# A change to a kernel

A Trainium2 kernel in raw Bass. Each change is traced through the code before it is run; then its result is given, and at the end why.

## The inputs

From the reference program:

~~~python
kernel_name = 'mk_sandwich_d1_jaxref_r8_4e29d8'
~~~

The reference program's inputs, by name, type and shape:

~~~text
L0_attn_x: float32 [16, 512, 128]
L0_attn_ln_w: float32 [4, 128]
L0_attn_ln_b: float32 [4, 128]
L0_attn_log_dt: float32 [4, 128]
L0_attn_A_re_log: float32 [4, 128, 32]
L0_attn_A_im: float32 [4, 128, 32]
L0_attn_C_re: float32 [4, 128, 32]
L0_attn_C_im: float32 [4, 128, 32]
L0_attn_D_skip: float32 [4, 128]
L0_attn_W_out: float32 [4, 256, 128]
L0_attn_b_out: float32 [4, 256]
L0_ffn_w1: float32 [8, 512, 128]
L0_ffn_w2: float32 [8, 128, 256]
L0_ffn_router_w: float32 [8, 128]
~~~

## The kernel

This version passes the check below. Parts that the changes do not touch are left out, as marked.

~~~python
import concourse.bass as bass
from concourse import mybir
from contextlib import ExitStack
P = 128
NL, H, N = 4, 128, 32
B, L = 16, 512
J = L // P
TILES = J * B
CHUNK = 16
CHUNKS = TILES // CHUNK
QUADS = TILES // 4
E, I = 8, 256
XT = 2 * CHUNK + E
NA, NB = 16, 32
GROUP = 8
GROUPS = H // GROUP
SLOTS = 4
KPAD = 128
KROW = KPAD + L
EPS = 1e-5
F32 = mybir.dt.float32
F16 = mybir.dt.float16
# ... lines 23 to 25 left out
ALU = mybir.AluOpType
ACT = mybir.ActivationFunctionType
AX = mybir.AxisListType
TWO_PI = 6.283185307179586
TWO_PI_HI = 6.28125
TWO_PI_LO = TWO_PI - TWO_PI_HI
Z_SCALE = 1024.0
K_SCALE = 8192.0
ROUND = 12582912.0
PI = 3.1415925
class Steps:
    def __init__(self, eng, sem, base=0):
        self.eng, self.sem, self.base, self.n = eng, sem, base, 0
    def done(self, ins):
        ins.then_inc(self.sem, 1)
        self.n += 1
    def after(self):
        self.eng.wait_ge(self.sem, self.base + self.n)
def n_at(n):
    return n if isinstance(n, int) else XT // 2
def tile_steps(eng, step):
    for n in range(6):
        step(n, n % 4, n // 4)
    with eng.Fori(0, (XT - 10) // 4) as i:
        for k in range(4):
            n = 6 + k
            step(i * 4 + n, n % 4, i + n // 4)
    for n in range(6 + (XT - 10) // 4 * 4, XT + 2):
        step(n, n % 4, n // 4)
def build(nc, x, a_re_log, a_im, c_re, c_im, log_dt, d_skip, ln_w, ln_b, w_out, b_out, b_rows, w1, w2, router, out):
    kd = nc.dram_tensor("kernels_dram", [NL, H, KROW, 2], F16)
    z_sorted = [nc.dram_tensor(f"z_sorted{c}", [XT * P, H], F32) for c in range(CHUNKS)]
    y_sorted = [nc.dram_tensor(f"y_sorted{c}", [XT * P, H], F32) for c in range(CHUNKS)]
    ctx = ExitStack()
    with ctx:
        def sb(name, shape):
            return ctx.enter_context(nc.sbuf_tensor(name, shape, F32))
        def sem(name):
            return ctx.enter_context(nc.semaphore(name))
        bank = [ctx.enter_context(nc.psum_tensor(f"bank{i}", [P, 512], F32)) for i in range(8)]
        hres = sb("hres", [P, TILES, H])
        zbuf = sb("zbuf", [P, TILES * H])
        ybuf = sb("ybuf", [P, TILES, H])
# ... lines 69 to 73 left out
        ln_tmp = sb("ln_tmp", [P, CHUNK, H])
# ... lines 75 to 83 left out
        ident = sb("ident", [P, P])
# ... lines 85 to 95 left out
        glu_work = sb("glu_work", [P, 4, 2, 512])
# ... lines 97 to 107 left out
        def big(buf, at, n):
            return buf[:, at:at + H * n].rearrange("p (h n) -> p h n", h=H)
# ... lines 110 to 126 left out
        at = [0]
        def part(n, *dims):
            piece = toep_flat[:, at[0]:at[0] + n]
            at[0] += n
            return piece
        w1_sb = part(E * 2 * I).rearrange("p (e n) -> p e n", e=E)
        w2_sb = part(E * 2 * H).rearrange("p (e c n) -> p e c n", e=E, c=2)
        route = part(12 * CHUNK * E).rearrange("p (k t e) -> p k t e", k=12, e=E)
        z2T = part(1024).rearrange("p (s n) -> p s n", s=2)
        x_tile = part(4 * H).rearrange("p (s n) -> p s n", s=4)
        xT = part(2 * P).rearrange("p (s n) -> p s n", s=2)
        gate_act = part(2 * I).rearrange("p (s n) -> p s n", s=2)
        inner = part(2 * I).rearrange("p (s n) -> p s n", s=2)
        innerT = part(2 * I).rearrange("p (s n) -> p s n", s=2)
        y_tile = part(4 * H).rearrange("p (s n) -> p s n", s=4)
        slot = part(2 * TILES).bitcast(U32).rearrange("p (k t) -> p k t", k=2)
        weight = part(2 * TILES).rearrange("p (k t) -> p k t", k=2)
# ... lines 144 to 182 left out
        s_glu, s_back, s_hadd = sem("glu_done"), sem("back_done"), sem("h_added")
        s_x2, s_z2, s_z2T, s_z2sb = sem("x_reloaded"), sem("z2_ready"), sem("z2T_psum"), sem("z2T_ready")
        s_logits, s_lread, s_rexp, s_mask = sem("logits"), sem("logits_read"), sem("router_exp"), sem("mask_ready")
        s_prefix, s_slots, s_mc = sem("prefix_psum"), sem("slots_ready"), sem("moe_const")
        s_fill, s_ew = sem("sorted_zeroed"), sem("expert_weights")
        s_scat = [sem(f"scattered{c}") for c in range(CHUNKS)]
        s_gath = [sem(f"gathered{c}") for c in range(CHUNKS)]
        s_xt = [sem(f"x_tile_loaded{k}") for k in range(4)]
        s_yt = [sem(f"expert_y_stored{k}") for k in range(4)]
        s_xT, s_xTsb, s_hid, s_silu, s_inner = (sem("xT_psum"), sem("xT_ready"), sem("hidden_psum"),
                                                sem("silu_done"), sem("inner_ready"))
        s_iT, s_iTsb, s_yps, s_yout = (sem("innerT_psum"), sem("innerT_ready"), sem("expert_y_psum"), sem("expert_y_ready"))
        s_res, s_out = sem("result_ready"), sem("out_stored")
        block = ctx.enter_context(nc.Block())
        @block.sync
        def _(sp):
            sp.dma_start(par[:, 0, :], a_re_log).then_inc(s_par, 16)
            for layer in range(NL):
                sp.dma_start(par[layer * N:(layer + 1) * N, 1, :],
                             bass.AP(log_dt.tensor, layer * H, [[0, N], [1, H]])).then_inc(s_par, 16)
            for k, row_of in ((5, ln_w), (6, ln_b), (7, d_skip)):
                for layer in range(NL):
                    sp.dma_start(par[layer * N:(layer + 1) * N, k, :],
                                 bass.AP(row_of.tensor, layer * H, [[0, N], [1, H]])).then_inc(s_scale, 16)
            sp.dma_start(par[:, 2, :], a_im).then_inc(s_par, 16)
            sp.dma_start(par[:, 3, :], c_re).then_inc(s_par, 16)
            sp.dma_start(par[:, 4, :], c_im).then_inc(s_par, 16)
            sp.dma_start(hres[:, :, :], x).then_inc(s_x, 16)
            sp.dma_start(lnw[:, 0:NL, :], bass.AP(ln_w.tensor, 0, [[0, P], [H, NL], [1, H]])).then_inc(s_wts, 16)
            sp.dma_start(lnb[:, 0:NL, :], bass.AP(ln_b.tensor, 0, [[0, P], [H, NL], [1, H]])).then_inc(s_wts, 16)
            sp.dma_start(wo[:, :, :], w_out).then_inc(s_wts, 16)
            sp.dma_start(bo[:, :, :], b_out).then_inc(s_wts, 16)
            sp.dma_start(router_sb[:, :], router).then_inc(s_wts, 16)
            sp.wait_ge(s_const, 1)
            sp.dma_start(kd[:, :, 0:KPAD, :].rearrange("l h k i -> h l (k i)"),
                         zeros.bitcast(F16)).then_inc(s_kz, 16)
            for c in range(CHUNKS):
                sp.dma_start(z_sorted[c][:, :].rearrange("(p n k) h -> p n (k h)", p=P, k=4),
                             ln_tmp[:, 0:4, :].rearrange("p a h -> p (a h)").unsqueeze(1)
                             .to_broadcast([P, XT // 4, 4 * H])).then_inc(s_fill, 16)
            sp.wait_ge(s_ksb, 2 + H // 16)
            sp.dma_start(b_row, b_rows[:, 0, :].rearrange("(o l) h -> o l h", o=1)).then_inc(s_brow, 16)
            for layer in range(NL):
# ... lines 226 to 236 left out
                        sp.dma_start(toep16[:, s].rearrange("p g l k -> p g (l k)"), src).then_inc(s_toep[s], 16)
            sp.wait_ge(s_yT, NL * TILES // 4)
            sp.dma_start(ybuf[:, :, :], x).then_inc(s_x2, 16)
            sp.dma_start(w1_sb, w1).then_inc(s_ew, 16)
            sp.dma_start(w2_sb, w2).then_inc(s_ew, 16)
            def load(c, n, k):
                sp.dma_start(x_tile[:, k, :], z_sorted[c][bass.ds(n * P, P), :]).then_inc(s_xt[k], 16)
            def store(c, n, k):
                sp.wait_ge(s_yout, n + (c * XT + 1))
                sp.dma_start(y_sorted[c][bass.ds(n * P, P), :], y_tile[:, k, :]).then_inc(s_yt[k], 16)
            for c in range(CHUNKS):
                if c == 0:
                    sp.wait_ge(s_scat[0], 16 * 2 * CHUNK)
                    for k in range(4):
                        load(0, k, k)
                with sp.Fori(0, XT // 4 - 1) as i:
                    for k in range(4):
                        store(c, i * 4 + k, k)
                        load(c, i * 4 + (4 + k), k)
                for k in range(4):
                    store(c, XT - 4 + k, k)
                    if c + 1 < CHUNKS:
                        if k == 0:
                            sp.wait_ge(s_scat[c + 1], 16 * 2 * CHUNK)
                        load(c + 1, k, k)
            for c in range(CHUNKS):
                sp.wait_ge(s_res, c + 1)
                sp.dma_start(out[:, c * CHUNK:(c + 1) * CHUNK, :], hres[:, c * CHUNK:(c + 1) * CHUNK, :]).then_inc(s_out, 16)
            sp.wait_ge(s_out, 16 * CHUNKS)
        @block.gpsimd
        def _(pool):
            nc.gpsimd.memset(ln_tmp[:, 0:4, :], 0.0).then_inc(s_const, 1)
            nc.gpsimd.iota(iota[:, 0:NB], pattern=[[1, NB]], base=0, channel_multiplier=0,
                           allow_small_or_imprecise_dtypes=True).then_inc(s_iota, 1)
            nc.gpsimd.iota(iota[:, NB:NB + NA], pattern=[[NB, NA]], base=0, channel_multiplier=0,
                           allow_small_or_imprecise_dtypes=True).then_inc(s_iota, 1)
            nc.gpsimd.memset(ident[:, :], 0.0).then_inc(s_sel, 1)
            nc.gpsimd.memset(d_sel[:, :, :], 0.0).then_inc(s_sel, 1)
            nc.gpsimd.memset(neg_half[:, :], -0.5).then_inc(s_sel, 1)
            nc.gpsimd.memset(half_pi[:, :], TWO_PI / 4).then_inc(s_iota, 1)
            nc.gpsimd.memset(lnw[:, NL, :], Z_SCALE).then_inc(s_sel, 1)
            nc.gpsimd.memset(same_layer, 0.0).then_inc(s_same0, 1)
            pool.wait_ge(s_same0, 1)
            for layer in range(NL):
                rows = slice(layer * N, (layer + 1) * N)
                nc.gpsimd.memset(same_layer[rows, rows], 1.0).then_inc(s_same, 1)
            pool.wait_ge(s_same, NL)
            nc.gpsimd.memset(lnb[:, NL, :], 0.0).then_inc(s_sel, 1)
            pool.wait_ge(s_sel, 5)
            nc.gpsimd.affine_select(out=ident[:, :], in_=ident[:, :], compare_op=ALU.not_equal, fill=1.0,
                                    base=0, pattern=[[-1, P]], channel_multiplier=1).then_inc(s_sel, 1)
# ... lines 288 to 297 left out
            def root(i):
                pool.wait_ge(s_var, i + 1)
                nc.gpsimd.tensor_tensor(rstd[:, :], var[:, :], neg_half[:, :], ALU.pow).then_inc(s_rstd, 1)
            def weigh(i, w):
                pool.wait_ge(s_norm, (i + 1) * CHUNK)
                nc.gpsimd.tensor_tensor(ln_tmp[:, :, :], ln_tmp[:, :, :],
                                        w.to_broadcast([P, CHUNK, H]), ALU.mult).then_inc(s_wmul, 1)
            for c in range(CHUNKS):
                root(2 * c)
                root(2 * c + 1)
                if c == 0:
                    pool.wait_ge(s_lnw, 2)
                weigh(c, lnw[:, 0:1, :])
            with pool.Fori(0, NL) as layer:
                for c in range(CHUNKS):
                    root(2 * CHUNKS + layer * CHUNKS + c)
                    if c == 0:
                        pool.wait_ge(s_lnw_cur, layer + 1)
                    weigh(CHUNKS + layer * CHUNKS + c, lnw_cur[:, :, :])
            pool.wait_ge(s_conv, SLOTS + NL * GROUPS)
            nc.gpsimd.iota(rank, pattern=[[-1, E]], base=E, channel_multiplier=0,
                           allow_small_or_imprecise_dtypes=True).then_inc(s_mc, 1)
            nc.gpsimd.iota(tile_no, pattern=[[1, XT]], base=0, channel_multiplier=0,
                           allow_small_or_imprecise_dtypes=True).then_inc(s_mc, 1)
            nc.gpsimd.memset(ones8, 1.0).then_inc(s_mc, 1)
            nc.gpsimd.memset(all_ones, 1.0).then_inc(s_mc, 1)
            pool.wait_ge(s_mc, 4)
            nc.gpsimd.affine_select(out=below, in_=all_ones, compare_op=ALU.is_gt, fill=0.0,
                                    base=0, pattern=[[1, P]], channel_multiplier=-1).then_inc(s_mc, 1)
            done = 2 * CHUNKS + NL * CHUNKS
            def scatter(c):
                pool.wait_ge(s_slots, c + 1)
                if c == 0:
                    pool.wait_ge(s_fill, 16 * CHUNKS)
                for k in range(2):
                    for t in range(c * CHUNK, (c + 1) * CHUNK):
                        nc.gpsimd.indirect_dma_start(
                            out=z_sorted[c][:, :], out_offset=bass.IndirectOffsetOnAxis(ap=slot[:, k, t:t + 1], axis=0),
                            in_=ybuf[:, t, :], in_offset=None).then_inc(s_scat[c], 16)
            def gather(c):
                for k in range(4):
                    pool.wait_ge(s_yt[k], 16 * (c + 1) * (XT // 4))
                for k in range(2):
                    for t in range(CHUNK):
                        nc.gpsimd.indirect_dma_start(
                            out=y_of[c][:, k, t, :], out_offset=None, in_=y_sorted[c][:, :],
                            in_offset=bass.IndirectOffsetOnAxis(ap=slot[:, k, c * CHUNK + t:c * CHUNK + t + 1], axis=0)
                        ).then_inc(s_gath[c], 16)
# ... lines 346 to 349 left out
            scatter(1)
            root(done + 3)
            scatter(2)
            scatter(3)
            for c in range(CHUNKS):
                if c == 2:
                    pool.wait_ge(s_scat[2], 16 * 2 * CHUNK)
                    pool.wait_ge(s_scat[3], 16 * 2 * CHUNK)
                gather(c)
            for c in range(CHUNKS):
                root(done + CHUNKS + c)
        @block.scalar
        def _(act):
            A = nc.scalar.activation
# ... lines 364 to 366 left out
            act.wait_ge(s_small, 1)
            A(sm[:, 3, :], sm[:, 1, :], ACT.Tanh, scale=0.5).then_inc(s_exp1, 1)
            act.wait_ge(s_pmag, 1)
            A(p_mag, p_mag, ACT.Exp).then_inc(s_pmag_done, 1)
# ... lines 371 to 375 left out
            A(sm[:, 5, :], sm[:, 4, :], ACT.Sin).then_inc(s_e2, 1)
            A(sm[:, 6, :], sm[:, 4, :], ACT.Sin, scale=0.5).then_inc(s_e2, 1)
            A(sm[:, 7, :], sm[:, 4, :], ACT.Abs).then_inc(s_act, 1)
            A(p_sin, p_ang, ACT.Sin).then_inc(s_ptrig, 1)
            act.wait_ge(s_ptrig, 1)
            A(p_ang, p_ang, ACT.Abs).then_inc(s_act, 1)
            act.wait_ge(s_act, 2)
            A(sm[:, 8, :], sm[:, 7, :], ACT.Sin, bias=half_pi[:, 0:1], scale=-1.0).then_inc(s_e2, 1)
            A(p_cnt, p_ang, ACT.Sin, bias=half_pi[:, 0:1], scale=-1.0).then_inc(s_ptrig, 1)
            act.wait_ge(s_qcyc, 2)
# ... lines 386 to 408 left out
            def normalize(i, tiles):
                act.wait_ge(s_norm_in, i + 1)
                for k in range(CHUNK):
                    A(ln_tmp[:, k, :], tiles(k), ACT.Identity, scale=rstd[:, k:k + 1],
                      bias=shift[:, k:k + 1]).then_inc(s_norm, 1)
            def high_part(i, c):
                act.wait_ge(s_zf, i + 1)
                A(z_conv[:, :, 0, c * CHUNK:(c + 1) * CHUNK].rearrange("p h t -> p t h"), ln_tmp[:, :, :],
                  ACT.Copy).then_inc(s_z1, 1)
# ... lines 418 to 420 left out
            with act.Fori(0, NL) as layer:
# ... lines 422 to 425 left out
                A(bu_cur[:, :], b_row[:, bass.ds(layer, 1), :].rearrange("p a n -> p (a n)"), ACT.Copy,
                  scale=0.5).then_inc(s_wo, 1)
                A(bo_cur[:, :], bo_half[:, bass.ds(layer, 1), :].rearrange("p a n -> p (a n)"), ACT.Copy).then_inc(s_bo, 1)
                A(unscale_cur[:, :], unscale[:, bass.ds(layer, 1)], ACT.Copy).then_inc(s_bo, 1)
                A(lnw_cur[:, :, :], lnw[:, bass.ds(layer + 1, 1), :], ACT.Copy).then_inc(s_lnw_cur, 1)
                act.wait_ge(s_bo, (layer + 1) * 2)
                def gelu(q):
                    act.wait_ge(s_yT, layer * QUADS + q + 1)
                    ap = bank[q % 2][:, :]
                    back = bass.AP(ap.tensor, ap.offset + P - 1, [list(ap.ap[0]), [P, 4], [-1, P]])
                    A(g_act[:, q % 2, :, :], back, ACT.Gelu_apprx_tanh, scale=unscale_cur[:, 0:1]).then_inc(s_gelu, 1)
                def tanh(q):
                    act.wait_ge(s_w, layer * QUADS + q + 1)
                    act.wait_ge(s_glu, layer * QUADS + q + 1)
                    A(g_tanh[:, q % 2, :], bank[4 + q % 2][:, :], ACT.Tanh, scale=0.5,
                      bias=bo_cur[:, 1:2]).then_inc(s_glu_in, 1)
# ... lines 442 to 449 left out
                    c, k = divmod(q - 9, 4)
                    if k == 0 and 0 <= c < CHUNKS:
                        high_part(CHUNKS + layer * CHUNKS + c, c)
            for c in range(CHUNKS):
                for q in range(c * 4, c * 4 + 4):
                    act.wait_ge(s_z2T, q + 1)
                    A(z2T[:, q % 2, :], bank[q % 2][:, :], ACT.Copy).then_inc(s_z2sb, 1)
                act.wait_ge(s_lread, c + 1)
                A(route[:, 1], route[:, 0], ACT.Exp).then_inc(s_rexp, 1)
            def xT_copy(n, k):
                act.wait_ge(s_xT, n + 1)
                A(xT[:, k % 2, :], bank[k % 2][:, 0:P], ACT.Copy).then_inc(s_xTsb, 1)
            def silu(n, k):
                act.wait_ge(s_hid, n + 1)
                A(gate_act[:, k % 2, :], bank[2 + k % 2][:, 0:I], ACT.Silu).then_inc(s_silu, 1)
            def step(first, n, k, d4):
                if n_at(n) < XT - 1:
                    xT_copy(first + n + 1, k + 1)
                if n_at(n) < XT:
                    silu(first + n, k)
                if n_at(n) >= 2:
                    m = (k - 2) % 4
                    act.wait_ge(s_yps, first + n - 1)
                    rounds = first // 4 + (d4 if k >= 2 else d4 - 1)
                    if not (isinstance(rounds, int) and rounds < 1):
                        act.wait_ge(s_yt[m], rounds * 16)
                    A(y_tile[:, m, :], bank[6 + m % 2][:, 0:H], ACT.Copy).then_inc(s_yout, 1)
            for c in range(CHUNKS):
                first = c * XT
                xT_copy(first, 0)
                tile_steps(act, lambda n, k, d4: step(first, n, k, d4))
        @block.tensor
        def _(pe):
            MM = nc.tensor.matmul
            pe.wait_ge(s_same, NL)
            pe.wait_ge(s_bound_in, 1)
            MM(bank[2][:, 0:H], same_layer, sm[:, 0, :], start=True, stop=True).then_inc(s_bound, 1)
            pe.wait_ge(s_pw, 1)
            nc.tensor.transpose(bank[3][:, 0:P], sm[:, 0, :], ident[:, :]).then_inc(s_pwT, 1)
            pe.wait_ge(s_sel, 7)
            pe.sem_inc(s_kps, 2)
# ... lines 491 to 508 left out
            with pe.Fori(0, NL) as layer:
# ... lines 510 to 523 left out
                def forward(q):
                    for t in range(4):
                        last = nc.tensor.transpose(bank[q % 2][:, t * P:(t + 1) * P], ybuf[:, q * 4 + t, :], ident[:, :])
                    last.then_inc(s_yT, 1)
                def weights(q):
                    pe.wait_ge(s_gelu, layer * QUADS + q + 1)
                    pe.wait_ge(s_glu, layer * QUADS + q + 1)
                    g = g_act[:, q % 2, :, :].rearrange("p a t -> p (a t)")
                    MM(bank[4 + q % 2][:, :], wo_cur[:, H:2 * H], g, start=True, stop=True)
                    MM(bank[2 + q % 2][:, :], wo_cur[:, 0:H], g, start=True, stop=False)
                    MM(bank[2 + q % 2][:, :], bu_cur[:, :], ones[:, :], start=False, stop=True).then_inc(s_w, 1)
                def backward(q):
                    pe.wait_ge(s_glu, 2 + layer * QUADS + q + 1)
                    pe.wait_ge(s_hadd, layer * QUADS + q + 1)
                    for t in range(4):
                        last = nc.tensor.transpose(bank[6 + q % 2][:, t * P:(t + 1) * P],
                                                   g_out[:, q % 2, t * P:(t + 1) * P], ident[:, :])
                    last.then_inc(s_back, 1)
                forward(0)
                for q in range(QUADS + 2):
# ... lines 544 to 546 left out
                        weights(q)
                    if q >= 2:
                        backward(q - 2)
            pe.wait_ge(s_mc, 5)
            for c in range(CHUNKS):
                pe.wait_ge(s_z2, c + 1)
                for q in range(c * 4, c * 4 + 5):
                    if q < c * 4 + 4:
                        if q >= 2:
                            pe.wait_ge(s_z2sb, q - 1)
                        for t in range(4):
                            last = nc.tensor.transpose(bank[q % 2][:, t * P:(t + 1) * P], ybuf[:, q * 4 + t, :], ident[:, :])
                        last.then_inc(s_z2T, 1)
                    if q > c * 4:
                        pe.wait_ge(s_z2sb, q)
                        if q == c * 4 + 1 and c > 0:
                            pe.wait_ge(s_lread, c)
                        for t in range(4):
                            at_t = ((q - 1) % 4 * 4 + t) * E
                            last = MM(bank[6][:, at_t:at_t + E], z2T[:, (q - 1) % 2, t * P:(t + 1) * P], router_sb[:, :],
                                      start=True, stop=True)
                last.then_inc(s_logits, 1)
                pe.wait_ge(s_mask, c + 1)
                if c > 0:
# ... lines 571 to 576 left out
                for t in range(CHUNK):
                    last = MM(bank[7][:, CHUNK * E:CHUNK * E + E], all_ones, mask[:, t, :],
                              start=(t == 0), stop=(t == CHUNK - 1))
                last.then_inc(s_prefix, 1)
            pe.wait_ge(s_ew, 32)
            pe.wait_ge(s_slots, CHUNKS)
            def transpose_in(n, k, rounds):
                pe.wait_ge(s_xt[k % 4], rounds * 16)
                nc.tensor.transpose(bank[k % 2][:, 0:P], x_tile[:, k % 4, :], ident[:, :]).then_inc(s_xT, 1)
            def step(c, n, k, d4):
                first = c * XT
                if n_at(n) < XT - 1:
                    transpose_in(first + n + 1, (k + 1) % 4, first // 4 + d4 + (1 if k < 3 else 2))
                if n_at(n) < XT:
                    e = pe.value_load(owner[0:1, c, bass.ds(n, 1)], min_val=0, max_val=E - 1)
                    pe.wait_ge(s_xTsb, first + n + 1)
                    MM(bank[2 + k % 2][:, :], xT[:, k % 2, :], w1_sb[:, bass.ds(e, 1), :].rearrange("p a n -> p (a n)"),
                       start=True, stop=True).then_inc(s_hid, 1)
                if 1 <= n_at(n) < XT + 1:
                    m = (k - 1) % 2
                    pe.wait_ge(s_inner, first + n)
                    for half in range(2):
                        last = nc.tensor.transpose(bank[4 + m][:, half * P:(half + 1) * P],
                                                   inner[:, m, half * P:(half + 1) * P], ident[:, :])
                    last.then_inc(s_iT, 1)
                if n_at(n) >= 2:
                    e = pe.value_load(owner[0:1, c, bass.ds(n - 2, 1)], min_val=0, max_val=E - 1)
                    m = k % 2
                    pe.wait_ge(s_iTsb, first + n - 1)
                    if not (isinstance(first + n, int) and first + n < 4):
                        pe.wait_ge(s_yout, first + n - 3)
                    for half in range(2):
                        last = MM(bank[6 + m][:, 0:H], innerT[:, m, half * P:(half + 1) * P],
                                  w2_sb[:, bass.ds(e, 1), half, :].rearrange("p a n -> p (a n)"),
                                  start=(half == 0), stop=(half == 1))
                    last.then_inc(s_yps, 1)
            for c in range(CHUNKS):
                transpose_in(c * XT, 0, c * XT // 4 + 1)
                tile_steps(pe, lambda n, k, d4: step(c, n, k, d4))
        @block.vector
        def _(dve):
            V = nc.vector
            TT, STT, TS = V.tensor_tensor, V.scalar_tensor_tensor, V.tensor_scalar
# ... lines 620 to 622 left out
            st = Steps(dve, s_dve)
            def turns(ang, cnt, after_count=None):
                st.done(TS(cnt, ang, 1.0 / TWO_PI, ROUND, ALU.mult, ALU.add))
                st.after()
                st.done(TS(cnt, cnt, ROUND, None, ALU.subtract))
                st.after()
                st.done(STT(ang, cnt, -TWO_PI_HI, ang, ALU.mult, ALU.add))
                st.after()
                st.done(STT(ang, cnt, -TWO_PI_LO, ang, ALU.mult, ALU.add))
                st.after()
                if after_count is not None:
                    dve.sem_inc(after_count, 1)
                return TS(ang, ang, PI, -PI, ALU.min, ALU.max)
            def over(v, n):
                return v.unsqueeze(2).to_broadcast([P, H, n])
# ... lines 638 to 690 left out
            def magnitude(out, a):
                return TS(out.bitcast(U32), a.bitcast(U32), 0x7FFFFFFF, None, ALU.bitwise_and)
            def power(out, a):
                return TS(out.bitcast(U32), a.bitcast(U32), 0x7F800000, None, ALU.bitwise_and)
# ... lines 695 to 780 left out
            def prepare(sp, i, chunk_no):
                dve.wait_ge(s_rstd, chunk_no + 1)
                STT(shift[:, :], mean[:, :], -1.0, rstd[:, :], ALU.mult, ALU.mult).then_inc(s_norm_in, 1)
            def bias(i, which):
                dve.wait_ge(s_wmul, i + 1)
                TT(ln_tmp[:, :, :], ln_tmp[:, :, :], lnb[:, which, :].to_broadcast([P, CHUNK, H]),
                   ALU.add).then_inc(s_zf, 1)
            def low_part(i, c):
                dve.wait_ge(s_z1, i + 1)
                hi, lo = (z_conv[:, :, k, c * CHUNK:(c + 1) * CHUNK].rearrange("p h t -> p t h") for k in range(2))
                TT(lo, ln_tmp[:, :, :], hi, ALU.subtract).then_inc(s_z, 1)
            def row(buf, t):
                return buf[:, bass.ds(t, 1), :].rearrange("p a h -> p (a h)")
# ... lines 794 to 811 left out
            LAYER_STEPS = CHUNKS * 22
# ... lines 813 to 822 left out
                def glu(q):
                    dve.wait_ge(s_glu_in, layer * QUADS + q + 1)
                    STT(g_out[:, q % 2, :], g_tanh[:, q % 2, :], 1.0, bank[2 + q % 2][:, :],
                        ALU.add, ALU.mult).then_inc(s_glu, 1)
                def residual(q):
                    dve.wait_ge(s_back, layer * QUADS + q + 1)
                    h4 = hres[:, q * 4:(q + 1) * 4, :].rearrange("p t h -> p (t h)")
                    TT(h4, bank[6 + q % 2][:, :], h4, ALU.add).then_inc(s_hadd, 1)
                    dve.wait_ge(s_hadd, 2 + layer * QUADS + q + 1)
                    for k in range(4):
                        sp.done(V.bn_stats(stats[:, (q % 4) * 4 + k, :], hres[:, q * 4 + k, :]))
# ... lines 834 to 854 left out
            for c in range(CHUNKS):
# ... lines 856 to 864 left out
                for k in range(CHUNK):
                    last = TS(ybuf[:, c * CHUNK + k, :], hres[:, c * CHUNK + k, :], mean[:, k:k + 1], rstd[:, k:k + 1],
                              ALU.subtract, ALU.mult)
                    if k < CHUNK - 1:
                        st.done(last)
                last.then_inc(s_z2, 1)
                R = [route[:, k] for k in range(12)]
                one = [route[:, k, :, 0:1] for k in range(12)]
                def wide(v):
                    return v.to_broadcast([P, CHUNK, E])
                if c == 0:
                    dve.wait_ge(s_mc, 5)
                dve.wait_ge(s_logits, c + 1)
                gates = bank[6][:, 0:CHUNK * E].rearrange("p (t e) -> p t e", e=E)
                st.done(V.tensor_reduce(one[2], gates, AX.X, ALU.max))
                st.after()
                TT(R[0], gates, wide(one[2]), ALU.subtract).then_inc(s_lread, 1)
                dve.wait_ge(s_rexp, c + 1)
                st.done(V.tensor_reduce(one[3], R[1], AX.X, ALU.add))
# ... lines 884 to 902 left out
                        st.after()
                        left = R[6]
                TT(mask, R[10], R[11], ALU.add).then_inc(s_mask, 1)
                for k in range(2):
                    st.done(TT(R[8 + k], R[10 + k], R[5], ALU.mult))
                st.after()
                for k in range(2):
# ... lines 910 to 935 left out
                    st.done(V.tensor_reduce(slot_f[:, k, :].unsqueeze(2), R[2 + k], AX.X, ALU.add))
                st.after()
                V.tensor_copy(slot[:, :, tiles], slot_f[:, :, :]).then_inc(s_slots, 1)
            def step(first, n, k):
                if n_at(n) < XT:
                    dve.wait_ge(s_silu, first + n + 1)
                    TT(inner[:, k % 2, :], bank[2 + k % 2][:, I:2 * I], gate_act[:, k % 2, :], ALU.mult).then_inc(s_inner, 1)
                if 1 <= n_at(n) < XT + 1:
                    m = (k - 1) % 2
                    dve.wait_ge(s_iT, first + n)
                    V.tensor_copy(innerT[:, m, :], bank[4 + m][:, 0:I]).then_inc(s_iTsb, 1)
            for c in range(CHUNKS):
                tile_steps(dve, lambda n, k, d4: step(c * XT, n, k))
            for c in range(CHUNKS):
                dve.wait_ge(s_gath[c], 16 * 2 * CHUNK)
                y1, y2 = y_of[c][:, 0], y_of[c][:, 1]
# ... lines 952 to 964 left out
                tiles = slice(c * CHUNK, (c + 1) * CHUNK)
                TT(hres[:, tiles, :], y1, hres[:, tiles, :], ALU.add).then_inc(s_res, 1)
_NAMES = ("x", "a_re_log", "a_im", "c_re", "c_im", "log_dt", "d_skip", "ln_w", "ln_b", "w_out", "b_out", "b_rows",
          "w1", "w2", "router")
def kernel(**inputs):
# ... lines 970 to 983 left out
    for name, a in zip(_NAMES, laid):
        a = np.ascontiguousarray(a)
        arrays[f"in_{name}"] = a
        args.append(nc.dram_tensor(f"in_{name}", a.shape, mybir.dt.from_np(a.dtype), kind="ExternalInput").ap())
    args.append(nc.dram_tensor("out_0", (P, TILES, H), F32, kind="ExternalOutput").ap())
# ... lines 989 to 993 left out
~~~

## The check

Each version is built for the chip and then run in the instruction-level simulator with its race detector on. The run must end, and the outputs must be finite and agree with the reference within bounds. A version can fail by a data race, a semaphore race, a deadlock, NaN or inf, wrong values, a read of memory that it has not written, or a refusal by the build. The simulator fills memory that was never written with NaN and refuses most reads of bytes that still belong to an earlier tile.

## Change 1, to the kernel above

~~~diff
--- before.py
+++ after.py
@@ -11,6 +11,7 @@
 QUADS = TILES // 4
 E, I = 8, 256
 XT = 2 * CHUNK + E
+RING = 8
 NA, NB = 16, 32
 GROUP = 8
 GROUPS = H // GROUP
@@ -31,6 +32,8 @@
 TWO_PI_LO = TWO_PI - TWO_PI_HI
 Z_SCALE = 1024.0
 K_SCALE = 8192.0
+W_SCALE = 256.0
+I_SCALE = 16.0
 ROUND = 12582912.0
 PI = 3.1415925
 class Steps:
@@ -44,17 +47,18 @@
 def n_at(n):
     return n if isinstance(n, int) else XT // 2
 def tile_steps(eng, step):
+    def straight(n):
+        step(n, n % RING, lambda o, d: (n + o) // d)
     for n in range(6):
-        step(n, n % 4, n // 4)
-    with eng.Fori(0, (XT - 10) // 4) as i:
-        for k in range(4):
-            n = 6 + k
-            step(i * 4 + n, n % 4, i + n // 4)
-    for n in range(6 + (XT - 10) // 4 * 4, XT + 2):
-        step(n, n % 4, n // 4)
+        straight(n)
+    with eng.Fori(0, (XT - 10) // RING) as i:
+        for n in range(6, 6 + RING):
+            step(i * RING + n, n % RING, lambda o, d, n=n: i * (RING // d) + (n + o) // d)
+    for n in range(6 + (XT - 10) // RING * RING, XT + 2):
+        straight(n)
 def build(nc, x, a_re_log, a_im, c_re, c_im, log_dt, d_skip, ln_w, ln_b, w_out, b_out, b_rows, w1, w2, router, out):
     kd = nc.dram_tensor("kernels_dram", [NL, H, KROW, 2], F16)
-    z_sorted = [nc.dram_tensor(f"z_sorted{c}", [XT * P, H], F32) for c in range(CHUNKS)]
+    z_sorted = [nc.dram_tensor(f"z_sorted{c}", [XT * P, 2 * H], F16) for c in range(CHUNKS)]
     y_sorted = [nc.dram_tensor(f"y_sorted{c}", [XT * P, H], F32) for c in range(CHUNKS)]
     ctx = ExitStack()
     with ctx:
@@ -129,15 +133,21 @@
             piece = toep_flat[:, at[0]:at[0] + n]
             at[0] += n
             return piece
-        w1_sb = part(E * 2 * I).rearrange("p (e n) -> p e n", e=E)
-        w2_sb = part(E * 2 * H).rearrange("p (e c n) -> p e c n", e=E, c=2)
+        w1_stage = glu_work[:].rearrange("p a b n -> p (a b n)").rearrange("p (e n) -> p e n", e=E)
+        w2_stage = glu_work[:, 0:2].rearrange("p a b n -> p (a b n)").rearrange("p (e n) -> p e n", e=E)
+        w1_16 = part(E * 2 * I).bitcast(F16).rearrange("p (k e n) -> p k e n", k=2, e=E)
+        w2_16 = part(E * 2 * H).bitcast(F16).rearrange("p (k e n) -> p k e n", k=2, e=E)
+        z_pair = [part(CHUNK * H)] + [ybuf[:, c * CHUNK:(c + 1) * CHUNK, :].rearrange("p t h -> p (t h)")
+                                      for c in range(CHUNKS - 1)]
+        z_pair = [z.bitcast(F16).rearrange("p (t k h) -> p t k h", k=2, h=H) for z in z_pair]
+        ident16 = part(P // 2).bitcast(F16)
         route = part(12 * CHUNK * E).rearrange("p (k t e) -> p k t e", k=12, e=E)
         z2T = part(1024).rearrange("p (s n) -> p s n", s=2)
-        x_tile = part(4 * H).rearrange("p (s n) -> p s n", s=4)
-        xT = part(2 * P).rearrange("p (s n) -> p s n", s=2)
+        x_tile = part(RING * H).bitcast(F16).rearrange("p (s n) -> p s n", s=RING)
+        xT = part(2 * P).bitcast(F16).rearrange("p (s n) -> p s n", s=2)
         gate_act = part(2 * I).rearrange("p (s n) -> p s n", s=2)
         inner = part(2 * I).rearrange("p (s n) -> p s n", s=2)
-        innerT = part(2 * I).rearrange("p (s n) -> p s n", s=2)
+        inner16 = part(4 * I).bitcast(F16).rearrange("p (s k n) -> p s k n", s=4, k=2)
         y_tile = part(4 * H).rearrange("p (s n) -> p s n", s=4)
         slot = part(2 * TILES).bitcast(U32).rearrange("p (k t) -> p k t", k=2)
         weight = part(2 * TILES).rearrange("p (k t) -> p k t", k=2)
@@ -187,11 +197,12 @@
         s_fill, s_ew = sem("sorted_zeroed"), sem("expert_weights")
         s_scat = [sem(f"scattered{c}") for c in range(CHUNKS)]
         s_gath = [sem(f"gathered{c}") for c in range(CHUNKS)]
-        s_xt = [sem(f"x_tile_loaded{k}") for k in range(4)]
+        s_xt = [sem(f"x_tile_loaded{k}") for k in range(RING)]
+        s_id16, s_whi, s_wlo, s_zhi, s_zlo = sem("ident16_ready"), sem("weights_high"), sem("weights_low"), sem("z_pair_high"), sem("z_pair_low")
         s_yt = [sem(f"expert_y_stored{k}") for k in range(4)]
         s_xT, s_xTsb, s_hid, s_silu, s_inner = (sem("xT_psum"), sem("xT_ready"), sem("hidden_psum"),
                                                 sem("silu_done"), sem("inner_ready"))
-        s_iT, s_iTsb, s_yps, s_yout = (sem("innerT_psum"), sem("innerT_ready"), sem("expert_y_psum"), sem("expert_y_ready"))
+        s_ihi, s_ilo, s_yps, s_yout = (sem("inner_high"), sem("inner_low"), sem("expert_y_psum"), sem("expert_y_ready"))
         s_res, s_out = sem("result_ready"), sem("out_stored")
         block = ctx.enter_context(nc.Block())
         @block.sync
@@ -218,8 +229,8 @@
                          zeros.bitcast(F16)).then_inc(s_kz, 16)
             for c in range(CHUNKS):
                 sp.dma_start(z_sorted[c][:, :].rearrange("(p n k) h -> p n (k h)", p=P, k=4),
-                             ln_tmp[:, 0:4, :].rearrange("p a h -> p (a h)").unsqueeze(1)
-                             .to_broadcast([P, XT // 4, 4 * H])).then_inc(s_fill, 16)
+                             ln_tmp[:, 0:4, :].rearrange("p a h -> p (a h)").bitcast(F16).unsqueeze(1)
+                             .to_broadcast([P, XT // 4, 8 * H])).then_inc(s_fill, 16)
             sp.wait_ge(s_ksb, 2 + H // 16)
             sp.dma_start(b_row, b_rows[:, 0, :].rearrange("(o l) h -> o l h", o=1)).then_inc(s_brow, 16)
             for layer in range(NL):
@@ -237,28 +248,33 @@
                         sp.dma_start(toep16[:, s].rearrange("p g l k -> p g (l k)"), src).then_inc(s_toep[s], 16)
             sp.wait_ge(s_yT, NL * TILES // 4)
             sp.dma_start(ybuf[:, :, :], x).then_inc(s_x2, 16)
-            sp.dma_start(w1_sb, w1).then_inc(s_ew, 16)
-            sp.dma_start(w2_sb, w2).then_inc(s_ew, 16)
-            def load(c, n, k):
+            sp.wait_ge(s_back, NL * QUADS)
+            sp.dma_start(w1_stage, w1).then_inc(s_ew, 16)
+            sp.wait_ge(s_wlo, 1)
+            sp.dma_start(w2_stage, w2.rearrange("p e c n -> p e (c n)")).then_inc(s_ew, 16)
+            def load(c, n, k, transposed):
+                if transposed is not None:
+                    sp.wait_ge(s_xT, transposed)
                 sp.dma_start(x_tile[:, k, :], z_sorted[c][bass.ds(n * P, P), :]).then_inc(s_xt[k], 16)
             def store(c, n, k):
                 sp.wait_ge(s_yout, n + (c * XT + 1))
-                sp.dma_start(y_sorted[c][bass.ds(n * P, P), :], y_tile[:, k, :]).then_inc(s_yt[k], 16)
+                sp.dma_start(y_sorted[c][bass.ds(n * P, P), :], y_tile[:, k % 4, :]).then_inc(s_yt[k % 4], 16)
             for c in range(CHUNKS):
                 if c == 0:
                     sp.wait_ge(s_scat[0], 16 * 2 * CHUNK)
-                    for k in range(4):
-                        load(0, k, k)
-                with sp.Fori(0, XT // 4 - 1) as i:
-                    for k in range(4):
-                        store(c, i * 4 + k, k)
-                        load(c, i * 4 + (4 + k), k)
-                for k in range(4):
-                    store(c, XT - 4 + k, k)
+                    for k in range(RING):
+                        load(0, k, k, None)
+                with sp.Fori(0, XT // RING - 1) as i:
+                    for k in range(RING):
+                        load(c, i * RING + (RING + k), k, i * RING + (c * XT + k + 1))
+                        store(c, i * RING + k, k)
+                for k in range(RING):
+                    n = XT - RING + k
                     if c + 1 < CHUNKS:
                         if k == 0:
                             sp.wait_ge(s_scat[c + 1], 16 * 2 * CHUNK)
-                        load(c + 1, k, k)
+                        load(c + 1, k, k, c * XT + n + 1)
+                    store(c, n, k)
             for c in range(CHUNKS):
                 sp.wait_ge(s_res, c + 1)
                 sp.dma_start(out[:, c * CHUNK:(c + 1) * CHUNK, :], hres[:, c * CHUNK:(c + 1) * CHUNK, :]).then_inc(s_out, 16)
@@ -327,13 +343,14 @@
             done = 2 * CHUNKS + NL * CHUNKS
             def scatter(c):
                 pool.wait_ge(s_slots, c + 1)
+                pool.wait_ge(s_zlo, c + 1)
                 if c == 0:
                     pool.wait_ge(s_fill, 16 * CHUNKS)
                 for k in range(2):
                     for t in range(c * CHUNK, (c + 1) * CHUNK):
                         nc.gpsimd.indirect_dma_start(
                             out=z_sorted[c][:, :], out_offset=bass.IndirectOffsetOnAxis(ap=slot[:, k, t:t + 1], axis=0),
-                            in_=ybuf[:, t, :], in_offset=None).then_inc(s_scat[c], 16)
+                            in_=z_pair[c][:, t - c * CHUNK, :, :].rearrange("p k h -> p (k h)"), in_offset=None).then_inc(s_scat[c], 16)
             def gather(c):
                 for k in range(4):
                     pool.wait_ge(s_yt[k], 16 * (c + 1) * (XT // 4))
@@ -350,12 +367,14 @@
             scatter(1)
             root(done + 3)
             scatter(2)
+            pool.wait_ge(s_z2, CHUNKS)
+            gather(0)
             scatter(3)
-            for c in range(CHUNKS):
-                if c == 2:
-                    pool.wait_ge(s_scat[2], 16 * 2 * CHUNK)
-                    pool.wait_ge(s_scat[3], 16 * 2 * CHUNK)
-                gather(c)
+            gather(1)
+            for c in range(1, CHUNKS):
+                pool.wait_ge(s_scat[c], 16 * 2 * CHUNK)
+            gather(2)
+            gather(3)
             for c in range(CHUNKS):
                 root(done + CHUNKS + c)
         @block.scalar
@@ -450,34 +469,40 @@
                     c, k = divmod(q - 9, 4)
                     if k == 0 and 0 <= c < CHUNKS:
                         high_part(CHUNKS + layer * CHUNKS + c, c)
-            for c in range(CHUNKS):
+            A(ident16, ident[:, :], ACT.Copy).then_inc(s_id16, 1)
+            for c in range(CHUNKS):
+                if c < 2:
+                    act.wait_ge(s_ew, 16 * (c + 1))
+                    pairs, stage = ((w1_16, w1_stage), (w2_16, w2_stage))[c]
+                    A(pairs[:, 0], stage, ACT.Copy, scale=W_SCALE).then_inc(s_whi, 1)
                 for q in range(c * 4, c * 4 + 4):
                     act.wait_ge(s_z2T, q + 1)
                     A(z2T[:, q % 2, :], bank[q % 2][:, :], ACT.Copy).then_inc(s_z2sb, 1)
+                act.wait_ge(s_z2, c + 1)
+                if c > 0:
+                    act.wait_ge(s_zlo, c)
+                A(z_pair[c][:, :, 0, :], ybuf[:, c * CHUNK:(c + 1) * CHUNK, :], ACT.Copy, scale=Z_SCALE).then_inc(s_zhi, 1)
                 act.wait_ge(s_lread, c + 1)
                 A(route[:, 1], route[:, 0], ACT.Exp).then_inc(s_rexp, 1)
-            def xT_copy(n, k):
-                act.wait_ge(s_xT, n + 1)
-                A(xT[:, k % 2, :], bank[k % 2][:, 0:P], ACT.Copy).then_inc(s_xTsb, 1)
-            def silu(n, k):
-                act.wait_ge(s_hid, n + 1)
-                A(gate_act[:, k % 2, :], bank[2 + k % 2][:, 0:I], ACT.Silu).then_inc(s_silu, 1)
-            def step(first, n, k, d4):
-                if n_at(n) < XT - 1:
-                    xT_copy(first + n + 1, k + 1)
+            def step(first, n, k, div):
                 if n_at(n) < XT:
-                    silu(first + n, k)
+                    act.wait_ge(s_hid, n + (first + 1))
+                    A(gate_act[:, k % 2, :], bank[2 + k % 2][:, 0:I], ACT.Silu,
+                      scale=1.0 / (Z_SCALE * W_SCALE)).then_inc(s_silu, 1)
                 if n_at(n) >= 2:
                     m = (k - 2) % 4
-                    act.wait_ge(s_yps, first + n - 1)
-                    rounds = first // 4 + (d4 if k >= 2 else d4 - 1)
+                    act.wait_ge(s_yps, n + (first - 1))
+                    rounds = div(-2, 4) + first // 4
                     if not (isinstance(rounds, int) and rounds < 1):
                         act.wait_ge(s_yt[m], rounds * 16)
-                    A(y_tile[:, m, :], bank[6 + m % 2][:, 0:H], ACT.Copy).then_inc(s_yout, 1)
-            for c in range(CHUNKS):
-                first = c * XT
-                xT_copy(first, 0)
-                tile_steps(act, lambda n, k, d4: step(first, n, k, d4))
+                    A(y_tile[:, m, :], bank[6 + m % 2][:, 0:H], ACT.Copy,
+                      scale=1.0 / (I_SCALE * W_SCALE)).then_inc(s_yout, 1)
+                if n_at(n) < XT:
+                    act.wait_ge(s_inner, n + (first + 1))
+                    A(inner16[:, k % 4, 0, :], inner[:, k % 2, :], ACT.Copy,
+                      scale=I_SCALE / (Z_SCALE * W_SCALE)).then_inc(s_ihi, 1)
+            for c in range(CHUNKS):
+                tile_steps(act, lambda n, k, div: step(c * XT, n, k, div))
         @block.tensor
         def _(pe):
             MM = nc.tensor.matmul
@@ -578,41 +603,45 @@
                     last = MM(bank[7][:, CHUNK * E:CHUNK * E + E], all_ones, mask[:, t, :],
                               start=(t == 0), stop=(t == CHUNK - 1))
                 last.then_inc(s_prefix, 1)
-            pe.wait_ge(s_ew, 32)
+            pe.wait_ge(s_wlo, 2)
+            pe.wait_ge(s_id16, 1)
             pe.wait_ge(s_slots, CHUNKS)
-            def transpose_in(n, k, rounds):
-                pe.wait_ge(s_xt[k % 4], rounds * 16)
-                nc.tensor.transpose(bank[k % 2][:, 0:P], x_tile[:, k % 4, :], ident[:, :]).then_inc(s_xT, 1)
-            def step(c, n, k, d4):
-                first = c * XT
+            PARTS = ((0, 0), (0, 1), (1, 0))
+            def transpose_in(k, rounds):
+                pe.wait_ge(s_xt[k], rounds * 16)
+                for part_no in range(2):
+                    last = MM(bank[k % 2][:, part_no * P:(part_no + 1) * P], x_tile[:, k, part_no * H:(part_no + 1) * H],
+                              ident16, start=True, stop=True)
+                last.then_inc(s_xT, 1)
+            def step(first, c, n, k, div):
                 if n_at(n) < XT - 1:
-                    transpose_in(first + n + 1, (k + 1) % 4, first // 4 + d4 + (1 if k < 3 else 2))
+                    transpose_in((k + 1) % RING, div(1, RING) + (first // RING + 1))
                 if n_at(n) < XT:
                     e = pe.value_load(owner[0:1, c, bass.ds(n, 1)], min_val=0, max_val=E - 1)
-                    pe.wait_ge(s_xTsb, first + n + 1)
-                    MM(bank[2 + k % 2][:, :], xT[:, k % 2, :], w1_sb[:, bass.ds(e, 1), :].rearrange("p a n -> p (a n)"),
-                       start=True, stop=True).then_inc(s_hid, 1)
-                if 1 <= n_at(n) < XT + 1:
-                    m = (k - 1) % 2
-                    pe.wait_ge(s_inner, first + n)
-                    for half in range(2):
-                        last = nc.tensor.transpose(bank[4 + m][:, half * P:(half + 1) * P],
-                                                   inner[:, m, half * P:(half + 1) * P], ident[:, :])
-                    last.then_inc(s_iT, 1)
+                    pe.wait_ge(s_xTsb, n + (first + 1))
+                    if not (isinstance(n, int) and first + n < 2):
+                        pe.wait_ge(s_inner, n + (first - 1))
+                    for piece in range(2 * I // P):
+                        for i, (pw, px) in enumerate(PARTS):
+                            last = MM(bank[2 + k % 2][:, piece * P:(piece + 1) * P],
+                                      w1_16[:, pw, bass.ds(e, 1), piece * P:(piece + 1) * P].rearrange("p a n -> p (a n)"),
+                                      xT[:, k % 2, px * P:(px + 1) * P], start=(i == 0), stop=(i == 2))
+                    last.then_inc(s_hid, 1)
                 if n_at(n) >= 2:
                     e = pe.value_load(owner[0:1, c, bass.ds(n - 2, 1)], min_val=0, max_val=E - 1)
-                    m = k % 2
-                    pe.wait_ge(s_iTsb, first + n - 1)
-                    if not (isinstance(first + n, int) and first + n < 4):
-                        pe.wait_ge(s_yout, first + n - 3)
-                    for half in range(2):
-                        last = MM(bank[6 + m][:, 0:H], innerT[:, m, half * P:(half + 1) * P],
-                                  w2_sb[:, bass.ds(e, 1), half, :].rearrange("p a n -> p (a n)"),
-                                  start=(half == 0), stop=(half == 1))
+                    m = (k - 2) % 4
+                    pe.wait_ge(s_ilo, n + (first - 1))
+                    if not (isinstance(n, int) and first + n < 4):
+                        pe.wait_ge(s_yout, n + (first - 3))
+                    for piece in range(I // P):
+                        for i, (px, pw) in enumerate(PARTS):
+                            last = MM(bank[6 + m % 2][:, 0:H], inner16[:, m, px, piece * P:(piece + 1) * P],
+                                      w2_16[:, pw, bass.ds(e, 1), piece * H:(piece + 1) * H].rearrange("p a n -> p (a n)"),
+                                      start=(piece == 0 and i == 0), stop=(piece == 1 and i == 2))
                     last.then_inc(s_yps, 1)
             for c in range(CHUNKS):
-                transpose_in(c * XT, 0, c * XT // 4 + 1)
-                tile_steps(pe, lambda n, k, d4: step(c, n, k, d4))
+                transpose_in(0, c * XT // RING + 1)
+                tile_steps(pe, lambda n, k, div: step(c * XT, c, n, k, div))
         @block.vector
         def _(dve):
             V = nc.vector
@@ -874,6 +903,10 @@
                     return v.to_broadcast([P, CHUNK, E])
                 if c == 0:
                     dve.wait_ge(s_mc, 5)
+                if c < 2:
+                    dve.wait_ge(s_whi, c + 1)
+                    pairs, stage = ((w1_16, w1_stage), (w2_16, w2_stage))[c]
+                    STT(pairs[:, 1], stage, W_SCALE, pairs[:, 0], ALU.mult, ALU.subtract).then_inc(s_wlo, 1)
                 dve.wait_ge(s_logits, c + 1)
                 gates = bank[6][:, 0:CHUNK * E].rearrange("p (t e) -> p t e", e=E)
                 st.done(V.tensor_reduce(one[2], gates, AX.X, ALU.max))
@@ -903,6 +936,9 @@
                         st.after()
                         left = R[6]
                 TT(mask, R[10], R[11], ALU.add).then_inc(s_mask, 1)
+                dve.wait_ge(s_zhi, c + 1)
+                STT(z_pair[c][:, :, 1, :], ybuf[:, tiles, :], Z_SCALE, z_pair[c][:, :, 0, :],
+                    ALU.mult, ALU.subtract).then_inc(s_zlo, 1)
                 for k in range(2):
                     st.done(TT(R[8 + k], R[10 + k], R[5], ALU.mult))
                 st.after()
@@ -936,16 +972,26 @@
                     st.done(V.tensor_reduce(slot_f[:, k, :].unsqueeze(2), R[2 + k], AX.X, ALU.add))
                 st.after()
                 V.tensor_copy(slot[:, :, tiles], slot_f[:, :, :]).then_inc(s_slots, 1)
-            def step(first, n, k):
+            def xT_copy(n, k):
+                dve.wait_ge(s_xT, n + 1)
+                if not (isinstance(n, int) and n < 2):
+                    dve.wait_ge(s_hid, n - 1)
+                V.tensor_copy(xT[:, k % 2, :], bank[k % 2][:, 0:2 * P]).then_inc(s_xTsb, 1)
+            def step(first, n, k, div):
+                if n_at(n) < XT - 1:
+                    xT_copy(n + (first + 1), k + 1)
+                if 1 <= n_at(n) < XT + 1:
+                    dve.wait_ge(s_ihi, n + first)
+                    STT(inner16[:, (k - 1) % 4, 1, :], inner[:, (k - 1) % 2, :], I_SCALE / (Z_SCALE * W_SCALE),
+                        inner16[:, (k - 1) % 4, 0, :], ALU.mult, ALU.subtract).then_inc(s_ilo, 1)
                 if n_at(n) < XT:
-                    dve.wait_ge(s_silu, first + n + 1)
+                    dve.wait_ge(s_silu, n + (first + 1))
+                    if not (isinstance(n, int) and first + n < 2):
+                        dve.wait_ge(s_ilo, n + (first - 1))
                     TT(inner[:, k % 2, :], bank[2 + k % 2][:, I:2 * I], gate_act[:, k % 2, :], ALU.mult).then_inc(s_inner, 1)
-                if 1 <= n_at(n) < XT + 1:
-                    m = (k - 1) % 2
-                    dve.wait_ge(s_iT, first + n)
-                    V.tensor_copy(innerT[:, m, :], bank[4 + m][:, 0:I]).then_inc(s_iTsb, 1)
-            for c in range(CHUNKS):
-                tile_steps(dve, lambda n, k, d4: step(c * XT, n, k))
+            for c in range(CHUNKS):
+                xT_copy(c * XT, 0)
+                tile_steps(dve, lambda n, k, div: step(c * XT, n, k, div))
             for c in range(CHUNKS):
                 dve.wait_ge(s_gath[c], 16 * 2 * CHUNK)
                 y1, y2 = y_of[c][:, 0], y_of[c][:, 1]
~~~

### Trace

1. The diff, in order.
   - Constants: `RING = 8`, `W_SCALE`, `I_SCALE`.
   - `tile_steps`: trips of 8, with a `div` lambda.
   - `z_sorted`: fp16 rows of 2H.
   - Parts of `toep_flat`: `w1_16`, `w2_16`, `z_pair[0]`, `ident16`, a larger `x_tile`, fp16 `xT`, `inner16`. `z_pair[1..3]` lie on `ybuf`; the weight stages lie on `glu_work`.
   - Semaphores: 8 `s_xt`, `s_id16`, `s_whi`, `s_wlo`, `s_zhi`, `s_zlo`, `s_ihi`, `s_ilo`.
   - sync: fp16 fill, staged weights, load before store with a wait on `s_xT`.
   - gpsimd: scatters from `z_pair`, gathers interleaved.
   - scalar: high halves, silu, y copy. tensor: split matmuls. vector: low halves and `xT_copy`.

2. `tile_steps`. XT=40, so (40-10)//8 = 3 trips cover n=6..29. The straight parts are 0..5 and 30..41. `n_at` gives 20 inside the loop, and every guard (n<39, n<40, n>=2, 1<=n<41) holds for 6..29. `div(1,8)` at i=1, n=7 is 1+1=2, and the real tile 15+1=16 gives 16//8=2. The default `n=n` binds the value. The walk covers each tile once.

3. Shapes.
   - `w1_16`: 4096 words are 8192 halves = 2·8·512. `w2_16`: 2048 words are 4096 = 2·8·256.
   - `x_tile`: 1024 words are 2048 = 8·256. `inner16`: 1024 words are 2048 = 4·2·256. `z_pair[0]`: 2048 words are 16·2·128 halves.
   - `w1_stage` is 4·2·512 = 8·512, and `w2_stage` is 2048 = 8·256.
   - Fill: the destination inner size is 4·256=1024, the source 512 words bitcast is 1024.
   - The size of `toep_flat` and some parts are left out, so the total cannot be formed. The printed parts rise by 3136 words.

4. Does the arithmetic keep its meaning? `MM(bank, x_tile half, ident16)` gives x^T for high and low at columns 0 and 128. The next matmul has `w1_16` piece as lhsT and `xT` as rhs, giving hidden × token in four pieces: gate in 0:256, up in 256:512. `inner` is then already hidden-major, so `inner16[..., piece]` as lhsT and `w2_16[..., piece*H]` as rhs give token × H. This is why the transposes of `inner` can go. Scales: silu divides by Z·W, `inner` carries Z·W from up, it is reduced to 16·inner, and the y copy divides by 16·256. Three of four products are kept; the dropped low·low is about 2^-22. Values of z·1024 fit fp16 for a normalised row of 128 (at most about 11.3·1024 = 11600).

5. Accumulation bits. Four groups share bank 2 or 3, each opened and closed before the next. The Trainium skill's PSUM page says the first matmul clears the bits of the bank, not data, so a finished piece stays. In bank 6 or 7 one group runs from `piece == 0 and i == 0` to the end. The two starts in bank 0 or 1 accumulate nothing. Output is fp32.

6. Weight staging. Sync waits `s_back` 64 = NL·QUADS, loads w1, waits `s_wlo` 1, then loads w2 over the same bytes. Scalar reads w1 at `s_ew` 16, vector reads after `s_whi` 1, so both reads precede the w2 write. `s_ew` 16 cannot come from w2, which is issued after `s_wlo`. The last readers of `g_act`, `g_tanh` and `g_out` precede `s_back` 64 by way of `s_w`, `s_glu_in` and `s_glu`. Any other alias of `glu_work` is left out. Tensor waits `s_wlo` 2 and `s_id16` 1 before reading.

7. `z_pair[c]` over `ybuf` chunk c-1. Does scalar at c=1 overwrite live data? Chunk 0 of `ybuf` is read by tensor transposes (scalar waited `s_z2T` up to 8), by scalar's own high part and by vector's low part (`act.wait_ge(s_zlo, c)`). Scatter(0) reads `z_pair[0]`, not `ybuf`. Scatter(1) reads chunk 0 bytes and scatter(2) chunk 1; these are never rewritten until gathers. Vector's low part uses `tiles`, defined in left-out lines; the printed use in `slot[:, :, tiles]` fits the chunk slice. Scatter waits both `s_slots` and `s_zlo`.

8. Gathers. `y_of` is left out. The old wait on scatters 2 and 3 before gather 2 points to `ybuf` for the last two. Now scatters 1, 2 and 3 are all awaited before gather 2, covering `z_pair[1..3]`. Does gather(0) before scatter(3) hang? It wants `s_yt[k]` 160. Sync's tail of chunk 0 wants `s_scat[1]`, already issued. Tensor wants `s_slots` 4, which vector reaches without scatter 3. Gather(1) needs the chunk 1 tail, so `s_scat[2]`: issued. The chunk 2 tail wants `s_scat[3]`, issued before gather(1). No cycle.

9. Load ring. Load of tile 8 (i=0, k=0) waits `s_xT` 1, the transpose of tile 0 in slot 0. Load of tile 40 waits 0·40+32+1=33, tile 32 in slot 0. Tensor's rounds for tile 40 are 40//8+1=6 on `s_xt[0]`, and five loads of chunk 0 came first. One DMA per semaphore is in flight, since the transpose itself awaited the former one.

10. Banks and slots in steady state, step n.
   - Banks 0/1: transpose of n+1 overwrites n-1. The previous step waited `s_xTsb` n, so n-1 is copied. At a chunk start, step 39 waited 40.
   - `xT`: tile T waits `s_hid` T-1, so the matmul of T-2 is complete.
   - Banks 2/3: `s_inner` n-1 covers n-2, and vector read after `s_silu`, so scalar and vector are never together on that bank.
   - `inner[k%2]`: vector has waited `s_ihi` n (its high reads) and `s_ilo` n-1 (its own low read).
   - `inner16[k%4]` tile n overwrites n-4: scalar waited `s_yps` n-1 in that step. Tiles 40 and 41 rely on step 41's wait of 40.
   - Banks 6/7: tile n-2 after `s_yout` n-3, i.e. tile n-4 read; tile 40 waits 39, tile 38 in the same bank.
   - `gate_act[k%2]`: scalar waited `s_inner` n-1 at step n-2.
   - `y_tile`: tile 4 at n=6 waits `div(-2,4)`=1 round.

11. A cycle among engines? Tensor step n wants `s_ilo` n-1, vector step n-1, which wants `s_ihi` n-1, scalar step n-2, which wants `s_yps` n-3, tensor step n-2. Vector step n-1 begins with `xT_copy(n)`, needing `s_xT` n+1 (tensor step n-1) and `s_hid` n-1 (step n-2). Scalar step n wants `s_yps` n-1 before `s_inner` n+1; of scalar step n, vector step n needs only `s_silu` n+1, issued earlier by scalar. Tails: step 41 wants `s_ilo` 40, made by vector step 40 from scalar's `s_ihi` 40. Every chain goes back in step number.

12. Operands. Scalar and vector fp16 writes go to SBUF; no PSUM write is narrow. gpsimd does not touch PSUM. The dynamic slice moved to the stationary operand for `w1_16`; the value load it rests on is unchanged, and the Trainium skill does not say it is barred. The number of value loads per body doubles to 16; register handling is not printed.

13. Weighing. No printed line yields a race, hang or wrong value. Open points are the unprinted size of `toep_flat`, other users of `glu_work`, and the doubled loop body. The riskiest new access is `z_pair[c]` written over `ybuf` chunk c-1, closed by `act.wait_ge(s_zlo, c)` for earlier readers, and by the waits on `s_scat[1..3]` before gather(2) for the later overwrite. The forecast is a pass.

Verdict before the run: it passes the check (chance of passing: 81 in 100).

### Result

The version passed the check.

## Why change 1 passed

A near version failed with a semaphore race:

~~~text
SemaphoreRace: Activation (I-2373) increments semaphore 179:moe_const from 5 to 6 and is not ordered after Pool (I-1119)'s wait for it >= 4, which can be met by Pool (I-1114) (incremented it to 1), Pool (I-1115) (incremented it to 2), Pool (I-1116) (incremented it to 3), Pool (I-1117) (incremented it to 4) and also by Pool (I-1114) (incremented it to 1), Pool (I-1115) (incremented it to 2), Pool (I-1116) (incremented it to 3) and this update: on hardware the wait may pass after either.
~~~

From that version to this one:

~~~diff
--- before.py
+++ after.py
@@ -199,5 +199,5 @@
         s_gath = [sem(f"gathered{c}") for c in range(CHUNKS)]
         s_xt = [sem(f"x_tile_loaded{k}") for k in range(RING)]
-        s_whi, s_wlo, s_zhi, s_zlo = sem("weights_high"), sem("weights_low"), sem("z_pair_high"), sem("z_pair_low")
+        s_id16, s_whi, s_wlo, s_zhi, s_zlo = sem("ident16_ready"), sem("weights_high"), sem("weights_low"), sem("z_pair_high"), sem("z_pair_low")
         s_yt = [sem(f"expert_y_stored{k}") for k in range(4)]
         s_xT, s_xTsb, s_hid, s_silu, s_inner = (sem("xT_psum"), sem("xT_ready"), sem("hidden_psum"),
@@ -470,5 +470,5 @@
                     if k == 0 and 0 <= c < CHUNKS:
                         high_part(CHUNKS + layer * CHUNKS + c, c)
-            A(ident16, ident[:, :], ACT.Copy).then_inc(s_mc, 1)
+            A(ident16, ident[:, :], ACT.Copy).then_inc(s_id16, 1)
             for c in range(CHUNKS):
                 if c < 2:
@@ -573,5 +573,5 @@
                     if q >= 2:
                         backward(q - 2)
-            pe.wait_ge(s_mc, 6)
+            pe.wait_ge(s_mc, 5)
             for c in range(CHUNKS):
                 pe.wait_ge(s_z2, c + 1)
@@ -605,4 +605,5 @@
                 last.then_inc(s_prefix, 1)
             pe.wait_ge(s_wlo, 2)
+            pe.wait_ge(s_id16, 1)
             pe.wait_ge(s_slots, CHUNKS)
             PARTS = ((0, 0), (0, 1), (1, 0))
@@ -902,5 +903,5 @@
                     return v.to_broadcast([P, CHUNK, E])
                 if c == 0:
-                    dve.wait_ge(s_mc, 6)
+                    dve.wait_ge(s_mc, 5)
                 if c < 2:
                     dve.wait_ge(s_whi, c + 1)
~~~

The riskiest point is how `ident16` is announced. `A(ident16, ident[:, :], ACT.Copy).then_inc(s_id16, 1)` gives it a semaphore with one increment. The tensor queue meets `pe.wait_ge(s_id16, 1)` before the first matmul that reads `ident16`.

The near version put that increment on `s_mc`. Five Pool instructions also raise `s_mc`: two iotas, two memsets, then `affine_select`, which stands behind `pool.wait_ge(s_mc, 4)` and reads `all_ones`. The message says that the wait for 4 can be met by I-1114 to I-1117, or by I-1114 to I-1116 plus Activation I-2373. In the second case I-1117, by its place likely the `all_ones` memset, need not be complete. Nothing printed orders the scalar copy after Pool's wait, or after the four increments that the wait counts. In the run the increment came late, from 5 to 6; the checker rejects the missing order. Early passage of the wait is not run.

With `s_id16`, all printed increments of `s_mc` are Pool's. Four of them precede the wait and the fifth is issued after it, and the tensor and vector waits return to 5. The deciding rule comes from the message: a wait must not be satisfiable by different sets of increments in which one that is ordered neither after that wait nor after the increments it counts stands in for one of them.

The trace in hindsight. The forecast was right. Steps 6 to 11 decided it, by following the semaphores and slots. Recounted: 3136 added words, 16 value loads per body, `s_back` 64, `s_yt` 160, load wait 33 and rounds 6 for tile 40 all agree with the code.

The gap is that step 6 closes `ident16` with "`s_id16` 1" and never asks what a shared semaphore would do to `pool.wait_ge(s_mc, 4)`, the fault of the near version. Steps 3, 6, 7, 8 and 12 leaned on unprinted parts: the `toep_flat` size, the `glu_work` aliases, `tiles`, `y_of` and register handling. The pass settles these for the checker, along with the dynamic slice as stationary operand; it settles nothing about the chip.

To carry over. When a change adds a producer on another engine, check every existing lower wait on the semaphore it raises: if the new increment is ordered neither after that wait nor after the increments the wait counts on, it can stand in for one of them.
